# A change to a kernel

A Trainium2 kernel in raw Bass. Each change is traced through the code before it is run; then its result is given, and at the end why.

## The inputs

From the reference program:

~~~python
kernel_name = 'mk_recurrent_d1_jaxref_r4_062429'
_drawn_inputs = setup_inputs
def setup_inputs(seed: int=0):
    np.random.seed(seed)
    _w = jnp.asarray
    def _L0_attn_setup():
        import jax, jax.numpy as jnp
        import numpy as np
        DIM = 256
        NUM_HEADS = 16
        DIM_HEAD = DIM // NUM_HEADS
        NORM = DIM_HEAD ** (-0.5)
        key = jax.random.key(seed)
        k0, k1, k2, k3 = jax.random.split(key, 4)
        B, N = (2, 512)
        x = jax.random.normal(k0, (B, N, DIM), dtype=jnp.float32)
        Wq = jax.random.normal(k1, (NUM_HEADS, DIM_HEAD, DIM_HEAD), dtype=jnp.float32) * DIM_HEAD ** (-0.5)
        Wp = jax.random.normal(k2, (DIM, DIM), dtype=jnp.float32) * DIM ** (-0.5)
        bp = jax.random.normal(k3, (DIM,), dtype=jnp.float32) * 0.01
        return {'x': x, 'Wq': Wq, 'Wp': Wp, 'bp': bp}
    _L0_attn_in = _L0_attn_setup()
    def _L0_ffn_setup():
        import jax, jax.numpy as jnp
        import numpy as np
        import math
        BETA = 0.9
        THRESHOLD = 1.0
        NUM_STEPS = 5
        ALPHA = 2.0
        @jax.custom_vjp
        def spike_fn(u):
            return (u > 0).astype(u.dtype)
        def _spike_fwd(u):
            return (spike_fn(u), u)
        def _spike_bwd(u, g):
            s = jnp.pi / 2.0 * ALPHA * u
            return (g * (ALPHA / 2.0) / (1.0 + s * s),)
        spike_fn.defvjp(_spike_fwd, _spike_bwd)
        key = jax.random.key(seed)
        k1, k2, k3 = jax.random.split(key, 3)
        n_embd = 256
        x = jax.random.normal(k1, (4, 512, n_embd), dtype=jnp.float32)
        W_fc = jax.random.normal(k2, (4 * n_embd, n_embd), dtype=jnp.float32) / math.sqrt(n_embd)
        W_proj = jax.random.normal(k3, (n_embd, 4 * n_embd), dtype=jnp.float32) / math.sqrt(4 * n_embd)
        return {'x': x, 'W_fc': W_fc, 'W_proj': W_proj}
    _L0_ffn_in = _L0_ffn_setup()
    _d = {'L0_attn_x': _L0_attn_in['x'], 'L0_attn_Wq': _L0_attn_in['Wq'], 'L0_attn_Wp': _L0_attn_in['Wp'], 'L0_attn_bp': _L0_attn_in['bp'], 'L0_ffn_W_fc': _L0_ffn_in['W_fc'], 'L0_ffn_W_proj': _L0_ffn_in['W_proj']}
    _x0 = _d['L0_attn_x']
    _d['L0_attn_x'] = jax.random.normal(jax.random.fold_in(jax.random.key(seed), 1), (16, 1024, 256), dtype=_x0.dtype)
    del _x0
    return _d
def setup_inputs(seed=0):
    import zlib
    import numpy as np
    out = dict(_drawn_inputs(seed))
    spreads = {}
    factors = {'L0_attn_bp': 8.0}
    for name, (base, spread) in spreads.items():
        noise = np.random.default_rng([zlib.crc32(name.encode()), seed]).standard_normal(out[name].shape)
        drawn = base * np.exp(spread * noise) if base else spread * noise
        out[name] = jnp.asarray(drawn.astype(out[name].dtype))
    for name, factor in factors.items():
        out[name] = (out[name] * factor).astype(out[name].dtype)
    return out
~~~

## The kernel

This version passes the check below. Parts that the changes do not touch are left out, as marked.

~~~python
from contextlib import ExitStack
from concourse import mybir
FP32 = mybir.dt.float32
FP16 = mybir.dt.float16
BF16 = mybir.dt.bfloat16
INT32 = mybir.dt.int32
ALU = mybir.AluOpType
ACT = mybir.ActivationFunctionType
AX = mybir.AxisListType
B, N, D = 16, 1024, 256
H, DH = 16, 16
F = 4 * D
P = 128
TT = N // P
KD = D // P
KF = F // P
HALF = 512
NH = N // HALF
G = 4
NG = H // G
UNITS = NH * NG
STEPS = UNITS * TT
STRIP = P // G
ROUND = 2
LAG = 4
BLOCKS = {i: 1 for i in range(8)}
SHARE = [1] * 8
LAP = 2
BASES = (0, 64)
ROWS = 64 + 49
LN_EPS = 1e-5
BETA, THRESHOLD, SPIKE_STEPS = 0.9, 1.0, 5
QS = 1024.0
SCORE_SCALE = 4.0 / (QS * QS)
TWO_CROW = 0x6C006C00
CROW = 4096.0
SHIFT = 15.5
R2MAX = 130.0
XS = 1024.0
WS = 4096.0
HS = 64.0
RS = 1024.0
WMAX = 15.0
# ... lines 44 to 47 left out
        mem, spikes = np.float32(0), 0
        for _ in range(SPIKE_STEPS):
# ... lines 50 to 55 left out
        low, high = 0, int(np.float32(64.0).view(np.int32))
# ... lines 57 to 59 left out
        found.append(float(np.int32(high).view(np.float32)))
    return found
FC, Y, PROJ, XT, Q, C = "fc", "y", "proj", "xt", "q", "c"
COUNT = {FC: KF * NH, Y: TT // 2, PROJ: TT // 2, XT: KD * NH, Q: KD * NH, C: NH}
PREP = [(XT, k) for k in range(4)] + [(Q, k) for k in range(4)] + [(C, k) for k in range(2)]
TAIL = [(PROJ, k) for k in range(2, 4)]
BANK = {FC: [k % KF % 3 for k in range(16)], Y: [1, 2, 1, 2], PROJ: [2, 0, 2, 0], XT: [0, 0, 0, 0], Q: [2, 0, 1, 2], C: [1, 2]}
TERMS = ((0, 0), (0, 1), (1, 0))
PIECES = {FC: 6, Y: 48, PROJ: 12}
COLUMNS = {FC: 2, Y: 1, PROJ: 1}
PLAIN = {0: (Q, 0), 1: (Q, 1), 2: (Q, 2), 3: (Q, 3), 5: (C, 0), 6: (C, 1)}
def prep_groups(exact):
    return [group for group in PREP if not (exact and group[0] == C)]
def prep_bank(n):
    return n % 3
def stretches(first, last):
    return (0, 0, 22, 46, 64) if first else (0, 15, 30, 45, 60) if last else (0, 15, 32, 50, 64)
def streams(first, last):
    early = [[(0, FC, k) for k in range(1, 8)] + [(-1, PROJ, 2), (-1, PROJ, 3)],
             [(0, FC, k) for k in range(8)] + [(-1, PROJ, 2)]]
    second = [[(0, Y, 0), (0, FC, 8), (0, Y, 1)], [(-1, PROJ, 3), (0, Y, 1), (0, Y, 0)]]
    if first:
        early = [[], []]
        second = [[(0, Y, 0), (0, Y, 1), (0, FC, 8)], [(0, Y, 1), (0, Y, 0), None]]
    return [(early, [12] * 9), (second, [48, 48, 12] if first else [60, 48]),
            ([[(0, FC, k) for k in range(9, 16)] + [(0, PROJ, 0), (0, PROJ, 1)], [(0, FC, k) for k in range(8, 16)] + [(0, PROJ, 0)]], [12] * 9),
            ([[(0, Y, 2), None if last else (1, FC, 0), (0, Y, 3)], [(0, PROJ, 1), (0, Y, 3), (0, Y, 2)]], [60, 48])]
def slot_starts(begin, end, lengths):
    share = [SHARE[i % TT] for i in range(begin, end)]
    at, slot, starts = 0, begin, []
    for n, length in enumerate(lengths):
        goal = (at + length) / sum(lengths) * sum(share)
        upto = slot + 1
        while upto < end - (len(lengths) - n - 1) and sum(share[:upto - begin]) + SHARE[upto % TT] / 2 <= goal:
            upto += 1
        upto = end if n == len(lengths) - 1 else upto
        own = share[slot - begin:upto - begin]
        starts += [(at + length * sum(own[:i]) / sum(own), slot + i) for i in range(upto - slot)]
        at, slot = at + length, upto
    return starts
def plan(first, last, exact):
    slots, ends = [[] for _ in range(STEPS)], {}
    begins = stretches(first, last)
    for n, (pair, lengths) in enumerate(streams(first, last)):
        if not pair[0]:
            continue
        starts = slot_starts(begins[n], begins[n + 1], lengths)
        pieces = []
# ... lines 108 to 118 left out
        for at, rows, group, i in sorted(pieces):
# ... lines 120 to 128 left out
            if i == PIECES[kind] - 1 and later:
                ends[group] = slot + 0.99
        if last:
            continue
        whole = []
        if n == 1:
            whole = [(XT, k, (12 if first else 18) + k) for k in range(4)]
        if n == 2:
            at = [index for start, index in starts for half in range(9) if abs(start - 12 * half) < 1e-6]
            whole = [(kind, k, at[half]) for half, (kind, k) in PLAIN.items()]
        for kind, k, slot in whole:
            if not (exact and kind == C):
                slots[slot].append((1, kind, k, None, 0, True, True))
                ends[(1, kind, k)] = slot + 0.98
    if exact:
        for pieces in slots:
# ... lines 145 to 147 left out
        ends[group] = -1.0 + 0.1 * group[2]
    return ahead, slots, ends
def placed(first, last, at):
    usual, own = stretches(False, False), stretches(first, last)
    n = max(n for n in range(4) if usual[n] <= at)
    return own[n] + (at - usual[n]) * (own[n + 1] - own[n]) / (usual[n + 1] - usual[n])
# ... lines 154 to 161 left out
        self.pv_done = sem(f"{way}_pv_done")
        self.exp_done = sem(f"{way}_exp_done")
# ... lines 164 to 179 left out
        self.acct_set = sem(f"{way}_acct_set")
# ... lines 181 to 192 left out
        self.vones_set = sem(f"{way}_vones_set")
# ... lines 194 to 201 left out
def build(nc, x, wq_t, wq_e, wp_s, bp, wfc_t, wfc_rows, wproj_t, consts, q_scratch, c_scratch, q_own_scratch,
# ... lines 203 to 207 left out
    with ctx:
        def sb(name, shape, dtype):
            return ctx.enter_context(nc.sbuf_tensor(name, shape, dtype))
        def sem(name):
            return ctx.enter_context(nc.semaphore(name))
# ... lines 213 to 237 left out
        v_ones = sb("v_ones", [P, TT, H, STRIP], FP32)
        NE = 4 * ROUND
# ... lines 240 to 248 left out
        def halves(tensor):
            flat = tensor[:, :, :].rearrange("p a b -> p (a b)").bitcast(FP16)
            return flat.rearrange("p (s a b) -> p s a b", s=2, a=tensor.shape[1])
# ... lines 252 to 267 left out
        scores = [ctx.enter_context(nc.psum_tensor(f"scores{i}", [P, 2, HALF], FP32)) for i in range(2)]
        acc = ctx.enter_context(nc.psum_tensor("acc", [P, HALF], FP32))
        aux = [ctx.enter_context(nc.psum_tensor(f"aux{i}", [P, HALF], FP32)) for i in range(3)]
# ... lines 271 to 287 left out
        def wait(eng, semaphore, value):
            if not (isinstance(value, int) and value <= 0):
                eng.wait_ge(semaphore, value)
        def wait_apart(eng, semaphore, value):
            wait(eng, semaphore, value)
            eng.nop(nofuse=True)
# ... lines 294 to 297 left out
        def batches(eng, body):
            body(0, 0, True, False)
            with nc.Fori(1, B - LAP, LAP, engines=(eng.engine,), hint_back_edge=True) as b:
                for n in range(LAP):
                    body(b + n, (1 + n) % 2, False, False)
            body(B - 1, (B - 1) % 2, False, True)
# ... lines 304 to 366 left out
                def load_again(b, half):
                    wait(sp, s.out_done, b * 32 + 16 * half)
                    sp.dma_start(x_out[:, :, :], x_v[b, :, 4 * half:4 * half + 4, :]).then_inc(s.x_again, 16)
# ... lines 370 to 398 left out
                def body(b, parity, first, last):
                    if exact:
                        place_max(b)
                    elif last:
                        load_checks()
                    if not last:
                        load_x(b + 1)
                    if not first:
                        store_out(b - 1, 1)
                    load_again(b, 0)
                    if last:
                        if not exact:
                            collect_bound()
                        store_out(b, 0)
                        load_again(b, 1)
                        return
                    store_q(b + 1)
                    for g in range(NG - 1):
                        load_stack(b + 1, g)
                    store_out(b, 0)
                    load_again(b, 1)
                    load_stack(b + 1, NG - 1)
# ... lines 421 to 426 left out
        def _(pe):
            def run(s, exact):
# ... lines 429 to 454 left out
                def half_ready(b, kind, k):
                    return s.half_done[kind], b * COUNT[kind] + (k + 1 - (KF if kind == FC else 0))
                def whole_group(b, parity, kind, k, bank):
                    half = k // KF if kind == FC else k // 2
                    cols = slice(half * HALF, (half + 1) * HALF)
                    if kind == FC:
                        f = k % KF
                        for part in range(KD):
                            if exact:
                                ins = nc.tensor.matmul(bank[:, :], w_fc[:, part, f * P:(f + 1) * P], xn_t[parity][:, part, cols],
                                                       start=part == 0, stop=part == KD - 1)
                            else:
                                ins = product(bank[:, :], lambda x: w_fc16[:, x, part, f * P:(f + 1) * P],
                                              lambda x: xn_t16[parity][:, x, part, cols], part == 0, part == KD - 1)
                    elif kind == Y:
                        for t in range(2):
                            col = (2 * k + t) % 4 * P
                            for f in range(KF):
                                if t == 0:
                                    pe.wait_ge(s.h_set, b * 16 + (8 * half + f + 1))
                                ins = nc.tensor.matmul(bank[:, t * D:(t + 1) * D], h_t[:, f, col:col + P], w_proj[:, f, :],
                                                       start=f == 0, stop=f == KF - 1)
                    elif kind == PROJ:
                        pe.wait_ge(s.res_set, b * 8 + (4 * half + 4))
                        for t in range(2):
                            col = (2 * k + t) % 4 * P
                            for pair in range(2):
                                if exact:
                                    ins = nc.tensor.matmul(bank[:, t * D:(t + 1) * D], res[:, half, pair, col:col + P], w_p[:, pair, :],
                                                           start=pair == 0, stop=pair == 1)
                                else:
                                    ins = product(bank[:, t * D:(t + 1) * D], lambda x: res16[:, x, half, pair, col:col + P],
                                                  lambda x: w_p16[:, x, pair, :], pair == 0, pair == 1)
                    elif kind == XT:
                        chunk = k % 2
                        pe.wait_ge(s.xn_set, b * 8 + (4 * half + 4))
                        for t in range(4):
                            ins = nc.tensor.transpose(bank[:, t * P:(t + 1) * P],
                                                      x_tok[:, 4 * half + t, chunk * P:(chunk + 1) * P], ident)
                    elif kind == Q:
                        chunk = k % 2
                        pe.wait_ge(s.xnt_set, b * 4 + (k + 1))
                        if exact:
                            ins = nc.tensor.matmul(bank[:, :], w_q[:, chunk, :], xn_t[parity][:, chunk, cols], start=True, stop=True)
                        else:
                            ins = product(bank[:, :], lambda x: w_q16[:, x, chunk, :], lambda x: xn_t16[parity][:, x, chunk, cols])
                    else:
                        pe.wait_ge(s.sq_set, b * 4 + (2 * k + 2))
                        for chunk in range(KD):
                            ins = nc.tensor.matmul(bank[0:H, :], head_sum[:, chunk, :], q_sq[:, chunk, k * HALF:(k + 1) * HALF],
                                                   start=chunk == 0, stop=chunk == KD - 1)
                    ins.then_inc(s.pe_done[kind], 1)
                def pv(b, i):
                    unit, j = i // TT, i % TT
                    half, g = unit // NG, unit % NG
                    if j == 0:
                        wait(pe, s.acct_set, b * 8 + unit)
                        if half == 0:
                            pe.wait_ge(s.vones_set, b * 4 + (g + 1))
                    pe.wait_ge(s.exp_done, b * 128 + (2 * i + 2))
                    for n in range(G):
                        tile = (2 * i + n // 2) % NE
                        ins = nc.tensor.matmul(acc[STRIP * n:STRIP * (n + 1), :], v_ones[:, j, G * g + n, :],
                                               e[:, tile, n % 2, :], start=j == 0, stop=j == TT - 1)
                    ins.then_inc(s.pv_done, 1)
                def row_maxima(b):
                    for g in range(NG):
                        pe.wait_ge(s.stack_in[g], b * 64 + 64)
                    for i in range(H * TT):
                        head, t = i // TT, i % TT
                        base = BASES[head % 2]
                        if i >= 2:
                            pe.wait_ge(s.max_set, b * 129 + (i - 1))
                        for half in range(NH):
                            ins = nc.tensor.matmul(scores[i % 2][:, half, :],
                                                   q_rows[t // 4][base:base + DH, head // 2, t % 4 * P:(t % 4 + 1) * P],
                                                   q_rows[half][base:base + DH, head // 2, :], start=True, stop=True)
                        ins.then_inc(s.max_scored, 1)
                    pe.wait_ge(s.max_set, b * 129 + 128)
                    nc.tensor.transpose(scores[0][:, 0, 0:P], row_max[:, :, :].rearrange("p h t -> p (h t)"), ident) \
                        .then_inc(s.max_t, 1)
                    pe.wait_ge(s.max_in, b * 64 + 64)
                def score(bank, head, half, j):
# ... lines 538 to 543 left out
                    return nc.tensor.matmul(bank, pick_max[base:base + 33, :], q_rows[half][base:base + 33, at, :], start=False, stop=True)
                def score_tile(b, tile):
                    unit, j = tile // (2 * TT), tile // 2 % TT
                    half, g = unit // NG, unit % NG
                    if tile % (2 * TT) == 0 and half == 0 and not exact:
                        pe.wait_ge(s.stack_in[g], b * 224 + 224)
                    wait(pe, s.exp_done, b * 128 + (tile - 1))
                    for n in range(2):
                        ins = score(scores[tile % 2][:, n, :], G * g + 2 * (tile % 2) + n, half, j)
                    ins.then_inc(s.scored, 1)
# ... lines 554 to 575 left out
                def body(b, parity, first, last):
# ... lines 577 to 586 left out
                    def bank_free(group):
# ... lines 588 to 592 left out
                        return aux[bank]
                    def side(piece):
                        offset, kind, k, rows, i, begins, ends = piece
                        if begins and i == 0:
                            if first and not exact and (kind, k) == (Y, 0):
                                pe.wait_ge(proj_split, 2)
                            if first and not exact and (kind, k) == (PROJ, 0):
                                pe.wait_ge(wp_split, 2)
                            bank_free(piece[:3])
                        bank = aux[BANK[kind][k]]
                        if rows is None:
                            whole_group(b + offset, (parity + offset) % 2, kind, k, bank)
                            return
                        if ends and i == 0:
                            pe.wait_ge(*half_ready(b + offset, kind, k))
                        ins = half_piece(b + offset, (parity + offset) % 2, kind, k, rows, i, begins, ends, bank)
                        if ends and i == PIECES[kind] - 1:
                            ins.then_inc(s.pe_done[kind], 1)
                        if begins and i == PIECES[kind] - 1:
                            ins.then_inc(s.half_done[kind], 1)
                    if first and not exact:
                        pe.wait_ge(fc_split, 2)
                    for group in ahead:
                        bank = bank_free(group)
                        whole_group(b, parity, group[1], group[2], bank)
                    if first and not exact:
                        pe.wait_ge(wp_split, 3)
                    for i in range(STEPS):
                        for n in range(i - LAG, i - LAG + BLOCKS.get(i % TT, 0)):
                            if n >= 0:
                                pv(b, n)
                            elif not first:
                                pv(b - 1, STEPS + n)
                        if i % TT in BLOCKS:
                            score_tile(b, 2 * i)
                            if BLOCKS[i % TT] == 2:
                                score_tile(b, 2 * i + 1)
                        for piece in slots[i]:
                            side(piece)
                        if BLOCKS.get(i % TT) == 2:
                            score_tile(b, 2 * i + 2)
                        else:
                            score_tile(b, 2 * i + 1)
                batches(pe, body)
                for i in range(STEPS - LAG, STEPS):
                    pv(B - 1, i)
                for (kind, k), free in zip(TAIL, ((s.y_set, B * 4), (s.s_set, (B - 1) * 4 + 2))):
                    pe.wait_ge(*free)
                    whole_group(B - 1, (B - 1) % 2, kind, k, aux[BANK[kind][k]])
            run(bounded, False)
            in_general(pe, run)
        @block.scalar
        def _(act):
            def run(s, exact):
                def x_hi(k, bank):
                    chunk, half = k % 2, k // 2
                    act.wait_ge(s.pe_done[XT], k + 1)
                    nc.scalar.activation(xn_t16[0][:, 0, chunk, half * HALF:(half + 1) * HALF], bank[:, :], ACT.Copy,
                                         scale=XS).then_inc(s.xhi_set, 1)
                def tanh(b, k):
                    act.wait_ge(s.cnt_link, b * 20 + (k + 1) * 5)
                    nc.scalar.activation(y_sb[:, k % 2, :], cnt[:, k, :], ACT.Tanh, scale=0.5 / SPIKE_STEPS).then_inc(s.th_set, 1)
                if not exact:
                    act.wait_ge(wq_in, H * 16)
                    nc.scalar.activation(w_q16[:, 0, :, :], w_q[:, :, :], ACT.Copy, scale=WS).then_inc(wq_split, 1)
                if not exact:
                    for k in range(4):
                        x_hi(k, aux[prep_bank(k)])
                if not exact:
                    act.wait_ge(fc_staged, 16)
                    nc.scalar.activation(w_fc16[:, 0, :, :], fc_stage, ACT.Copy, scale=WS).then_inc(fc_split, 1)
                else:
                    act.wait_ge(folded, 2)
                    nc.scalar.activation(w_p[:, :, :], fold_bank, ACT.Copy).then_inc(fold_again, 1)
                def relu_ahead(k):
                    act.wait_ge(s.pe_done[FC], k + 1)
                    wait(act, s.h_set, k - 1)
                    nc.scalar.activation(r[:, k % 2, :], aux[BANK[FC][k]][:, :], ACT.Relu, scale=HS ** 0.5 / (XS * WS)).then_inc(s.relu_set, 1)
                if not exact:
                    act.wait_ge(folded, 1)
                    nc.scalar.activation(w_p16[:, 0, :, :], fold_bank, ACT.Copy, scale=WS).then_inc(wp_split, 1)
                    for k in range(KF):
                        relu_ahead(k)
                        if k == 1:
                            act.wait_ge(proj_staged, 16)
                            nc.scalar.activation(w_proj16[:, 0, :, :], proj_stage, ACT.Copy, scale=WS).then_inc(proj_split, 1)
                def body(b, parity, first, last):
                    tasks = [(0, 42), (1, 50)]
                    if not first:
                        tasks = [(-2, 8), (-1, 20)] + tasks
                    after = [(k, int(placed(first, last, at))) for k, at in tasks]
                    for i in range(STEPS):
                        for tile in range(2 * i, 2 * i + 2):
                            act.wait_ge(s.scored, b * 128 + (tile + 1))
                            wait(act, s.pv_done, b * 64 + (i - NE // 2 + 1))
                            nc.scalar.activation(e[:, tile % NE, :, :], scores[tile % 2][:, :, :], ACT.Exp,
                                                 scale=4.0 if exact else SCORE_SCALE).then_inc(s.exp_done, 1)
                        for k, at in after:
                            if at == i:
                                tanh(b - (k < 0), k % 4)
                batches(act, body)
                for k in range(2, 4):
                    tanh(B - 1, k)
            run(bounded, False)
            in_general(act, run)
        @block.vector
        def _(dve):
# ... lines 700 to 707 left out
            def run(s, exact):
                def ln_stats(b, t):
                    if t == 0:
                        dve.wait_ge(s.x_in, b * 16 + 16)
                        wait(dve, s.xn_set, b * 8)
                    nc.vector.bn_stats(stats[:, t, :], x_tok[:, t, :]).then_inc(s.stat_set, 1)
                    if t == TT - 1:
                        wait_apart(dve, s.rstd_set, b)
                        wait_apart(dve, s.stat_set, b * 8 + 8)
                        for u in range(TT):
                            nc.vector.bn_aggr(mean_var[:, u, :], stats[:, u, :]).then_inc(s.aggr_set, 1)
                def ln_apply(b, t):
                    dve.wait_ge(s.rstd_set, b + 1)
                    nc.vector.tensor_scalar(x_tok[:, t, :], x_tok[:, t, :], mean_var[:, t, 0:1], rstd[:, t:t + 1],
# ... lines 722 to 777 left out
                def relu(b, k, bank, ahead):
                    if not ahead:
                        dve.wait_ge(s.pe_done[FC], b * 16 + (k + 1))
                        wait(dve, s.h_set, b * 16 + (k - 1))
                        nc.vector.tensor_scalar(r[:, k % 2, :], bank[:, :], 0.0, 1.0 if exact else HS ** 0.5 / (XS * WS),
                                                ALU.max, ALU.mult).then_inc(s.relu_set, 1)
                    if exact:
                        return
                    wait(dve, s.pe_done[Y], b * 4 + (2 * (k // KF)))
                    dve.wait_ge(s.relu_set, b * 16 + (k + 1))
                    nc.vector.scalar_tensor_tensor(h_t16[:, 0, k % KF, :], bank[:, :], HS ** 0.5 / (XS * WS), r[:, k % 2, :],
                                                   ALU.mult, ALU.mult).then_inc(s.hhi_set, 1)
                def spikes(b, k, levels):
                    if levels[0] == 0:
                        dve.wait_ge(s.y_set, b * 4 + (k + 1))
                    link = b * 20 + k * 5
                    for n in levels:
# ... lines 795 to 798 left out
                        nc.vector.scalar_tensor_tensor(cnt[:, k, :], y_sb[:, k % 2, :], thresholds[n], cnt[:, k, :],
                                                       ALU.is_ge, ALU.add).then_inc(s.cnt_link, 1)
                def gate(b, k):
                    dve.wait_ge(s.th_set, b * 4 + (k + 1))
                    nc.vector.scalar_tensor_tensor(cnt[:, k, :], y_sb[:, k % 2, :], 1.0, cnt[:, k, :], ALU.add, ALU.mult).then_inc(s.gate_set, 1)
                def take_sums(b, unit):
                    wait(dve, s.scaled_set, b * 8 + unit)
                    if unit % 2 == 0:
                        wait(dve, s.res_set, b * 8 + unit)
                    dve.wait_ge(s.pv_done, b * 64 + (unit + 1) * TT)
                    nc.vector.transpose(acc_t[:, :, :].rearrange("p c r -> p (c r)"), acc[:, :]).then_inc(s.acct_set, 1)
                def normalise(b, unit):
                    own, sums = (slice(DH, STRIP), 0) if unit % 2 else (slice(0, DH), DH)
                    dve.wait_ge(s.acct_set, b * 8 + (unit + 1))
                    nc.vector.reciprocal(recip[:, :, :], acc_t[:, :, sums:sums + 1]).then_inc(s.recip_set, 1)
                    dve.wait_ge(s.recip_set, b * 8 + (unit + 1))
                    nc.vector.tensor_tensor(scaled_t[:, :, own], acc_t[:, :, own],
                                            recip[:, :, :].broadcast_to((P, HALF // STRIP, DH)), ALU.mult).then_inc(s.scaled_set, 1)
                def split_sums(b, pair):
                    wait(dve, s.pe_done[PROJ], (b - 1) * 4 + (2 * (pair // 2) + 2))
                    dve.wait_ge(s.scaled_set, b * 8 + (2 * pair + 2))
                    if exact:
# ... lines 821 to 834 left out
                def add_bias(b, k, bank):
                    dve.wait_ge(s.pe_done[PROJ], b * 4 + (k + 1))
                    wait(dve, s.comb_set, b * 4 + k)
                    for t in range(2):
                        here = slice(t * D, (t + 1) * D)
# ... lines 840 to 854 left out
                def row_maxima(b):
                    wait(dve, s.max_t, b)
                    for i in range(H * TT):
                        dve.wait_ge(s.max_scored, b * 128 + (i + 1))
                        nc.vector.tensor_reduce(row_max[:, i // TT, i % TT:i % TT + 1],
                                                scores[i % 2][:, :, :].rearrange("p a n -> p (a n)"), AX.X, ALU.max) \
                            .then_inc(s.max_set, 1)
                    dve.wait_ge(s.max_t, b + 1)
                    wait(dve, s.max_out, b * 16)
                    nc.vector.tensor_scalar(row_max_t, scores[0][:, 0, 0:P], -1.0, None, ALU.mult).then_inc(s.max_set, 1)
# ... lines 865 to 916 left out
                def body(b, parity, first, last):
# ... lines 918 to 920 left out
                    tasks = []
                    def usual(at):
                        return placed(first, last, at)
                    for (offset, kind, k), at in ends.items():
# ... lines 925 to 935 left out
                        if kind == C:
                            tasks.append((at, c_rows, (b + 1, k, bank)))
                    if not first:
                        for k in range(2, 4):
                            tasks.append((0.001 * k, y_out, (b - 1, k, aux[BANK[Y][k]])))
                        tasks += [(usual(at), task, args) for at, task, args in (
                            (0.9, spikes, (b - 1, 2, (0, 1))), (5.4, spikes, (b - 1, 2, (2, 3, 4))), (10.5, gate, (b - 1, 2)),
                            (16.2, spikes, (b - 1, 3, (0, 1))), (17.7, spikes, (b - 1, 3, (2, 3, 4))), (22.6, gate, (b - 1, 3)),
                            (15.6, combine, (b - 1, 2)), (23.6, combine, (b - 1, 3)))]
                    tasks += [(usual(at), task, args) for at, task, args in (
                        (37.3, spikes, (b, 0, (0, 1))), (39.4, spikes, (b, 0, (2, 3, 4))), (45.3, gate, (b, 0)),
                        (41.3, spikes, (b, 1, (0, 1))), (45.6, spikes, (b, 1, (2, 3, 4))), (52.5, gate, (b, 1)),
                        (50.6, combine, (b, 0)), (53.0, combine, (b, 1)))]
                    if last:
                        for k in range(2, 4):
                            tasks.append((60.5 + (k - 2), spikes, (b, k, range(SPIKE_STEPS))))
                    if not last:
                        stats_at, apply_at = (2.3, 7.6) if first else (7.2, 12.6)
                        for t in range(TT):
                            tasks.append((stats_at + 0.5 * t, ln_stats, (b + 1, t)))
                            tasks.append((apply_at + 0.5 * t, ln_apply, (b + 1, t)))
                    elif not exact:
                        tasks.append((usual(28.0), reduce_bounds, ()))
                        tasks.append((usual(39.0), set_flag, ()))
                    if first and not exact:
                        tasks.append((-0.85, split_fold, ()))
                        tasks.append((-0.65, split_lo, (w_proj16, proj_stage, proj_split)))
                    for unit in range(-1, UNITS - 1):
                        of, which = (b, unit) if unit >= 0 else (b - 1, UNITS - 1)
                        at = TT * unit + TT + LAG - 1 + 0.42
                        if unit >= 0 or not first:
                            tasks.append((at, take_sums, (of, which)))
                            tasks.append((at + 0.01, normalise, (of, which)))
                            if which % 2:
                                wait_for = 2.9 if unit == 1 else 0.6
                                tasks.append((at + wait_for, split_sums, (of, which // 2)))
                                tasks.append((at + wait_for + 0.01, turn_sums, (of, which // 2)))
                    for _, task, args in sorted(tasks, key=lambda task: task[0]):
                        task(*args)
                batches(dve, body)
                for k in range(2, 4):
# ... lines 977 to 987 left out
        def _(pool):
            nc.gpsimd.memset(v_ones[:, :, :, :], 1.0).then_inc(v_set, 1)
            pool.wait_ge(v_set, 1)
            nc.gpsimd.memset(key_row[1], TWO_CROW).then_inc(v_set, 1)
            pool.wait_ge(v_set, 2)
            def run(s, exact):
                def inv_std(b):
                    wait(pool, s.xn_set, b * 8)
                    wait_apart(pool, s.aggr_set, b * 8 + 8)
                    nc.gpsimd.tensor_scalar(var_eps[:, :], mean_var[:, :, 1], LN_EPS, None, ALU.add).then_inc(s.veps_set, 1)
                    pool.wait_ge(s.veps_set, b + 1)
                    nc.gpsimd.tensor_tensor(rstd[:, :], var_eps[:, :], minus_half[:, :], ALU.pow).then_inc(s.rstd_set, 1)
                def square_q(b, k):
                    chunk, half = k % 2, k // 2
                    cols = slice(half * HALF, (half + 1) * HALF)
                    pool.wait_ge(s.qhi_set, b * 4 + (k + 1))
                    wait(pool, s.pe_done[C], b * 2)
                    nc.gpsimd.tensor_tensor(q_sq[:, chunk, cols], q_hi[:, chunk, cols], q_hi[:, chunk, cols], ALU.mult).then_inc(s.sq_set, 1)
                def place_v(b, g):
                    wait(pool, s.pv_done, (b - 1) * 64 + (NG + g + 1) * TT)
                    wait_apart(pool, s.xn_set, b * 8 + 8)
                    at = 16 * (g % 2)
                    nc.gpsimd.tensor_copy(v_ones[:, :, G * g:G * g + G, at:at + DH],
                                          x_tok[:, :, G * g * DH:(G * g + G) * DH].rearrange("p t (h e) -> p t h e", h=G)).then_inc(s.vones_set, 1)
                def square_h(b, k):
                    f = k % KF
                    pool.wait_ge(s.relu_set, b * 16 + (k + 1))
                    wait(pool, s.pe_done[Y], b * 4 + (2 * (k // KF)))
                    tile = r[:, k % 2, :]
                    if exact:
                        nc.gpsimd.tensor_tensor(h_t[:, f, :], tile, tile, ALU.mult).then_inc(s.h_set, 1)
                        return
                    wait(pool, s.h_set, b * 16 + k)
                    nc.gpsimd.tensor_tensor(r_squared[:, :], tile, tile, ALU.mult).then_inc(s.rsq_set, 1)
                    pool.wait_ge(s.hhi_set, b * 16 + (k + 1))
                    pool.wait_ge(s.rsq_set, b * 16 + (k + 1))
                    nc.gpsimd.tensor_tensor(h_t16[:, 1, f, :], r_squared[:, :], h_t16[:, 0, f, :], ALU.subtract).then_inc(s.h_set, 1)
                def square_weights():
                    pool.wait_ge(checks_in, 2 * 16)
                    pool.wait_ge(s.q_out, B * 64)
                    pool.wait_ge(s.sq_set, B * 4)
                    for squares, w in ((fc_rows[:, :, :], fc_rows[:, :, :]), (proj_again[:, :, :], proj_again[:, :, :]),
                                       (wq_squares, w_q[:, :, :].rearrange("p k f -> p (k f)"))):
                        nc.gpsimd.tensor_tensor(squares, w, w, ALU.mult).then_inc(squared, 1)
                pool.wait_ge(w_set, 3)
                inv_std(0)
                if not exact:
# ... lines 1035 to 1038 left out
                def body(b, parity, first, last):
                    _, _, ends = plan(first, last, exact)
                    tasks = []
                    for (offset, kind, k), at in ends.items():
                        if kind == FC:
                            tasks.append((at, square_h, (b, k)))
                        if kind == Q and not exact:
                            tasks.append((at, square_q, (b + 1, k)))
                    if not last:
                        tasks.append((6.2 if first else 11.2, inv_std, (b + 1,)))
                        tasks += [(TT * (NG + g + 1) + LAG - 1 + 0.42, place_v, (b + 1, g)) for g in range(NG)]
                    elif not exact:
                        tasks.append((placed(first, last, 18.0), square_weights, ()))
                    for _, task, args in sorted(tasks, key=lambda task: task[0]):
                        task(*args)
                batches(pool, body)
            run(bounded, False)
            in_general(pool, run)
def kernel(L0_attn_x, L0_attn_Wq, L0_attn_Wp, L0_attn_bp, L0_ffn_W_fc, L0_ffn_W_proj):
# ... lines 1058 to 1077 left out
    args = {k: nc.dram_tensor(k, v.shape, FP32, kind="ExternalInput").ap() for k, v in arrays.items()}
    q_scratch = nc.dram_tensor("q_scratch", (H, 2, DH, N), FP16, kind="Internal").ap()
    c_scratch = nc.dram_tensor("c_scratch", (H, N), FP16, kind="Internal").ap()
    q_own_scratch = nc.dram_tensor("q_own_scratch", (H, DH, N), FP32, kind="Internal").ap()
    max_scratch = nc.dram_tensor("max_scratch", (P, P), FP32, kind="Internal").ap()
    bound_scratch = nc.dram_tensor("bound_scratch", (P, 1), FP32, kind="Internal").ap()
    out = nc.dram_tensor("out", (B, N, D), FP32, kind="ExternalOutput").ap()
# ... lines 1085 to 1089 left out
~~~

## The check

Each version is built for the chip and then run in the instruction-level simulator with its race detector on. The run must end, and the outputs must be finite and agree with the reference within bounds. A version can fail by a data race, a semaphore race, a deadlock, NaN or inf, wrong values, a read of memory that it has not written, or a refusal by the build. The simulator fills memory that was never written with NaN and refuses most reads of bytes that still belong to an earlier tile.

## Change 1, to the kernel above

~~~diff
--- before.py
+++ after.py
@@ -22,9 +22,9 @@
 STEPS = UNITS * TT
 STRIP = P // G
 ROUND = 2
-LAG = 4
-BLOCKS = {i: 1 for i in range(8)}
-SHARE = [1] * 8
+LAG = 7
+BLOCKS = {0: 3, 3: 4, 7: 3, 10: 3, 13: 3}
+TURNS = [(2 * TT * unit + at, length) for unit in range(UNITS) for at, length in BLOCKS.items()]
 LAP = 2
 BASES = (0, 64)
 ROWS = 64 + 49
@@ -63,17 +63,17 @@
 COUNT = {FC: KF * NH, Y: TT // 2, PROJ: TT // 2, XT: KD * NH, Q: KD * NH, C: NH}
 PREP = [(XT, k) for k in range(4)] + [(Q, k) for k in range(4)] + [(C, k) for k in range(2)]
 TAIL = [(PROJ, k) for k in range(2, 4)]
-BANK = {FC: [k % KF % 3 for k in range(16)], Y: [1, 2, 1, 2], PROJ: [2, 0, 2, 0], XT: [0, 0, 0, 0], Q: [2, 0, 1, 2], C: [1, 2]}
+BANK = {FC: [k % KF % 3 for k in range(16)], Y: [1, 2, 1, 2], PROJ: [2, 0, 2, 0], XT: [0, 0, 2, 0], Q: [1, 2, 0, 1], C: [2, 0]}
 TERMS = ((0, 0), (0, 1), (1, 0))
 PIECES = {FC: 6, Y: 48, PROJ: 12}
 COLUMNS = {FC: 2, Y: 1, PROJ: 1}
-PLAIN = {0: (Q, 0), 1: (Q, 1), 2: (Q, 2), 3: (Q, 3), 5: (C, 0), 6: (C, 1)}
+PLAIN = [(XT, 2), (XT, 3), (Q, 0), (Q, 1), (Q, 2), (Q, 3), (C, 0), (C, 1)]
 def prep_groups(exact):
     return [group for group in PREP if not (exact and group[0] == C)]
 def prep_bank(n):
     return n % 3
 def stretches(first, last):
-    return (0, 0, 22, 46, 64) if first else (0, 15, 30, 45, 60) if last else (0, 15, 32, 50, 64)
+    return (0, 0, 12, 29, 40) if first else (0, 9, 18, 27, 36) if last else (0, 9, 20, 30, 40)
 def streams(first, last):
     early = [[(0, FC, k) for k in range(1, 8)] + [(-1, PROJ, 2), (-1, PROJ, 3)],
              [(0, FC, k) for k in range(8)] + [(-1, PROJ, 2)]]
@@ -85,20 +85,14 @@
             ([[(0, FC, k) for k in range(9, 16)] + [(0, PROJ, 0), (0, PROJ, 1)], [(0, FC, k) for k in range(8, 16)] + [(0, PROJ, 0)]], [12] * 9),
             ([[(0, Y, 2), None if last else (1, FC, 0), (0, Y, 3)], [(0, PROJ, 1), (0, Y, 3), (0, Y, 2)]], [60, 48])]
 def slot_starts(begin, end, lengths):
-    share = [SHARE[i % TT] for i in range(begin, end)]
     at, slot, starts = 0, begin, []
     for n, length in enumerate(lengths):
-        goal = (at + length) / sum(lengths) * sum(share)
-        upto = slot + 1
-        while upto < end - (len(lengths) - n - 1) and sum(share[:upto - begin]) + SHARE[upto % TT] / 2 <= goal:
-            upto += 1
-        upto = end if n == len(lengths) - 1 else upto
-        own = share[slot - begin:upto - begin]
-        starts += [(at + length * sum(own[:i]) / sum(own), slot + i) for i in range(upto - slot)]
+        upto = max(slot + 1, begin + round((at + length) / sum(lengths) * (end - begin)))
+        starts += [(at + length * i / (upto - slot), slot + i) for i in range(upto - slot)]
         at, slot = at + length, upto
     return starts
 def plan(first, last, exact):
-    slots, ends = [[] for _ in range(STEPS)], {}
+    slots, ends = [[] for _ in TURNS], {}
     begins = stretches(first, last)
     for n, (pair, lengths) in enumerate(streams(first, last)):
         if not pair[0]:
@@ -132,10 +126,10 @@
             continue
         whole = []
         if n == 1:
-            whole = [(XT, k, (12 if first else 18) + k) for k in range(4)]
+            whole = [(XT, k, (8 if first else 12) + k) for k in range(2)]
         if n == 2:
             at = [index for start, index in starts for half in range(9) if abs(start - 12 * half) < 1e-6]
-            whole = [(kind, k, at[half]) for half, (kind, k) in PLAIN.items()]
+            whole = [(kind, k, at[half]) for half, (kind, k) in enumerate(PLAIN)]
         for kind, k, slot in whole:
             if not (exact and kind == C):
                 slots[slot].append((1, kind, k, None, 0, True, True))
@@ -504,19 +498,24 @@
                             ins = nc.tensor.matmul(bank[0:H, :], head_sum[:, chunk, :], q_sq[:, chunk, k * HALF:(k + 1) * HALF],
                                                    start=chunk == 0, stop=chunk == KD - 1)
                     ins.then_inc(s.pe_done[kind], 1)
-                def pv(b, i):
-                    unit, j = i // TT, i % TT
-                    half, g = unit // NG, unit % NG
-                    if j == 0:
-                        wait(pe, s.acct_set, b * 8 + unit)
-                        if half == 0:
-                            pe.wait_ge(s.vones_set, b * 4 + (g + 1))
-                    pe.wait_ge(s.exp_done, b * 128 + (2 * i + 2))
-                    for n in range(G):
-                        tile = (2 * i + n // 2) % NE
-                        ins = nc.tensor.matmul(acc[STRIP * n:STRIP * (n + 1), :], v_ones[:, j, G * g + n, :],
-                                               e[:, tile, n % 2, :], start=j == 0, stop=j == TT - 1)
-                    ins.then_inc(s.pv_done, 1)
+                def sums(b, at, upto):
+                    while at < upto:
+                        step, low = at // 2, at % 2
+                        high = 2 if at // 2 == (at + 1) // 2 and at + 1 < upto else low + 1
+                        unit, j = step // TT, step % TT
+                        half, g = unit // NG, unit % NG
+                        if j == 0 and low == 0:
+                            wait(pe, s.acct_set, b * 8 + unit)
+                            if half == 0:
+                                pe.wait_ge(s.vones_set, b * 4 + (g + 1))
+                        pe.wait_ge(s.exp_done, b * 128 + (2 * step + 2))
+                        cols = slice(low * HALF // 2, high * HALF // 2)
+                        for n in range(G):
+                            tile = (2 * step + n // 2) % NE
+                            ins = nc.tensor.matmul(acc[STRIP * n:STRIP * (n + 1), cols], v_ones[:, j, G * g + n, :], e[:, tile, n % 2, cols],
+                                                   start=j == 0 and low == 0, stop=j == TT - 1 and high == 2)
+                        ins.then_inc(s.pv_done, high - low)
+                        at += high - low
                 def row_maxima(b):
                     for g in range(NG):
                         pe.wait_ge(s.stack_in[g], b * 64 + 64)
@@ -617,25 +616,23 @@
                         whole_group(b, parity, group[1], group[2], bank)
                     if first and not exact:
                         pe.wait_ge(wp_split, 3)
-                    for i in range(STEPS):
-                        for n in range(i - LAG, i - LAG + BLOCKS.get(i % TT, 0)):
-                            if n >= 0:
-                                pv(b, n)
-                            elif not first:
-                                pv(b - 1, STEPS + n)
-                        if i % TT in BLOCKS:
-                            score_tile(b, 2 * i)
-                            if BLOCKS[i % TT] == 2:
-                                score_tile(b, 2 * i + 1)
-                        for piece in slots[i]:
+                    for (at, length), pieces in zip(TURNS, slots):
+                        if at >= LAG:
+                            sums(b, at - LAG, at - LAG + length)
+                        elif not first:
+                            sums(b - 1, 2 * STEPS + at - LAG, 2 * STEPS + at - LAG + length)
+                        score_tile(b, at)
+                        score_tile(b, at + 1)
+                        early = len(pieces) if length == 3 else len(pieces) * 3 // 5
+                        for piece in pieces[:early]:
                             side(piece)
-                        if BLOCKS.get(i % TT) == 2:
-                            score_tile(b, 2 * i + 2)
-                        else:
-                            score_tile(b, 2 * i + 1)
+                        score_tile(b, at + 2)
+                        for piece in pieces[early:]:
+                            side(piece)
+                        if length == 4:
+                            score_tile(b, at + 3)
                 batches(pe, body)
-                for i in range(STEPS - LAG, STEPS):
-                    pv(B - 1, i)
+                sums(B - 1, 2 * STEPS - LAG, 2 * STEPS)
                 for (kind, k), free in zip(TAIL, ((s.y_set, B * 4), (s.s_set, (B - 1) * 4 + 2))):
                     pe.wait_ge(*free)
                     whole_group(B - 1, (B - 1) % 2, kind, k, aux[BANK[kind][k]])
@@ -677,18 +674,18 @@
                             act.wait_ge(proj_staged, 16)
                             nc.scalar.activation(w_proj16[:, 0, :, :], proj_stage, ACT.Copy, scale=WS).then_inc(proj_split, 1)
                 def body(b, parity, first, last):
-                    tasks = [(0, 42), (1, 50)]
+                    tasks = [(0, 27), (1, 33)]
                     if not first:
-                        tasks = [(-2, 8), (-1, 20)] + tasks
-                    after = [(k, int(placed(first, last, at))) for k, at in tasks]
-                    for i in range(STEPS):
-                        for tile in range(2 * i, 2 * i + 2):
+                        tasks = [(-2, 4), (-1, 17)] + tasks
+                    after = [(k, int(placed(first, last, turn))) for k, turn in tasks]
+                    for turn, (at, length) in enumerate(TURNS):
+                        for tile in range(at, at + length):
                             act.wait_ge(s.scored, b * 128 + (tile + 1))
-                            wait(act, s.pv_done, b * 64 + (i - NE // 2 + 1))
+                            wait(act, s.pv_done, b * 128 + (2 * ((tile - NE) // 2) + 2))
                             nc.scalar.activation(e[:, tile % NE, :, :], scores[tile % 2][:, :, :], ACT.Exp,
                                                  scale=4.0 if exact else SCORE_SCALE).then_inc(s.exp_done, 1)
-                        for k, at in after:
-                            if at == i:
+                        for k, when in after:
+                            if when == turn:
                                 tanh(b - (k < 0), k % 4)
                 batches(act, body)
                 for k in range(2, 4):
@@ -805,7 +802,7 @@
                     wait(dve, s.scaled_set, b * 8 + unit)
                     if unit % 2 == 0:
                         wait(dve, s.res_set, b * 8 + unit)
-                    dve.wait_ge(s.pv_done, b * 64 + (unit + 1) * TT)
+                    dve.wait_ge(s.pv_done, b * 128 + (unit + 1) * 2 * TT)
                     nc.vector.transpose(acc_t[:, :, :].rearrange("p c r -> p (c r)"), acc[:, :]).then_inc(s.acct_set, 1)
                 def normalise(b, unit):
                     own, sums = (slice(DH, STRIP), 0) if unit % 2 else (slice(0, DH), DH)
@@ -939,35 +936,35 @@
                         for k in range(2, 4):
                             tasks.append((0.001 * k, y_out, (b - 1, k, aux[BANK[Y][k]])))
                         tasks += [(usual(at), task, args) for at, task, args in (
-                            (0.9, spikes, (b - 1, 2, (0, 1))), (5.4, spikes, (b - 1, 2, (2, 3, 4))), (10.5, gate, (b - 1, 2)),
-                            (16.2, spikes, (b - 1, 3, (0, 1))), (17.7, spikes, (b - 1, 3, (2, 3, 4))), (22.6, gate, (b - 1, 3)),
-                            (15.6, combine, (b - 1, 2)), (23.6, combine, (b - 1, 3)))]
+                            (0.3, spikes, (b - 1, 2, (0, 1))), (3.3, spikes, (b - 1, 2, (2, 3, 4))), (5.6, gate, (b - 1, 2)),
+                            (14.6, spikes, (b - 1, 3, (0, 1))), (15.6, spikes, (b - 1, 3, (2, 3, 4))), (18.6, gate, (b - 1, 3)),
+                            (9.6, combine, (b - 1, 2)), (19.2, combine, (b - 1, 3)))]
                     tasks += [(usual(at), task, args) for at, task, args in (
-                        (37.3, spikes, (b, 0, (0, 1))), (39.4, spikes, (b, 0, (2, 3, 4))), (45.3, gate, (b, 0)),
-                        (41.3, spikes, (b, 1, (0, 1))), (45.6, spikes, (b, 1, (2, 3, 4))), (52.5, gate, (b, 1)),
-                        (50.6, combine, (b, 0)), (53.0, combine, (b, 1)))]
+                        (25.3, spikes, (b, 0, (0, 1))), (26.6, spikes, (b, 0, (2, 3, 4))), (28.6, gate, (b, 0)),
+                        (31.9, spikes, (b, 1, (0, 1))), (32.6, spikes, (b, 1, (2, 3, 4))), (34.6, gate, (b, 1)),
+                        (30.4, combine, (b, 0)), (35.2, combine, (b, 1)))]
                     if last:
                         for k in range(2, 4):
-                            tasks.append((60.5 + (k - 2), spikes, (b, k, range(SPIKE_STEPS))))
+                            tasks.append((36.6 + (k - 2), spikes, (b, k, range(SPIKE_STEPS))))
                     if not last:
-                        stats_at, apply_at = (2.3, 7.6) if first else (7.2, 12.6)
+                        (stats_at, stats_by), (apply_at, apply_by) = ((2.0, 0.4), (5.4, 0.35)) if first else ((4.4, 0.55), (9.3, 0.5))
                         for t in range(TT):
-                            tasks.append((stats_at + 0.5 * t, ln_stats, (b + 1, t)))
-                            tasks.append((apply_at + 0.5 * t, ln_apply, (b + 1, t)))
+                            tasks.append((stats_at + stats_by * t, ln_stats, (b + 1, t)))
+                            tasks.append((apply_at + apply_by * t, ln_apply, (b + 1, t)))
                     elif not exact:
-                        tasks.append((usual(28.0), reduce_bounds, ()))
-                        tasks.append((usual(39.0), set_flag, ()))
+                        tasks.append((usual(17.0), reduce_bounds, ()))
+                        tasks.append((usual(24.0), set_flag, ()))
                     if first and not exact:
                         tasks.append((-0.85, split_fold, ()))
                         tasks.append((-0.65, split_lo, (w_proj16, proj_stage, proj_split)))
                     for unit in range(-1, UNITS - 1):
                         of, which = (b, unit) if unit >= 0 else (b - 1, UNITS - 1)
-                        at = TT * unit + TT + LAG - 1 + 0.42
+                        at = len(BLOCKS) * (unit + 1) + 1.4
                         if unit >= 0 or not first:
                             tasks.append((at, take_sums, (of, which)))
                             tasks.append((at + 0.01, normalise, (of, which)))
                             if which % 2:
-                                wait_for = 2.9 if unit == 1 else 0.6
+                                wait_for = {-1: 1.1, 1: 0.8, 3: 3.0, 5: 0.6}[unit]
                                 tasks.append((at + wait_for, split_sums, (of, which // 2)))
                                 tasks.append((at + wait_for + 0.01, turn_sums, (of, which // 2)))
                     for _, task, args in sorted(tasks, key=lambda task: task[0]):
@@ -1004,7 +1001,7 @@
                     wait(pool, s.pe_done[C], b * 2)
                     nc.gpsimd.tensor_tensor(q_sq[:, chunk, cols], q_hi[:, chunk, cols], q_hi[:, chunk, cols], ALU.mult).then_inc(s.sq_set, 1)
                 def place_v(b, g):
-                    wait(pool, s.pv_done, (b - 1) * 64 + (NG + g + 1) * TT)
+                    wait(pool, s.pv_done, (b - 1) * 128 + (NG + g + 1) * 2 * TT)
                     wait_apart(pool, s.xn_set, b * 8 + 8)
                     at = 16 * (g % 2)
                     nc.gpsimd.tensor_copy(v_ones[:, :, G * g:G * g + G, at:at + DH],
@@ -1045,10 +1042,10 @@
                         if kind == Q and not exact:
                             tasks.append((at, square_q, (b + 1, k)))
                     if not last:
-                        tasks.append((6.2 if first else 11.2, inv_std, (b + 1,)))
-                        tasks += [(TT * (NG + g + 1) + LAG - 1 + 0.42, place_v, (b + 1, g)) for g in range(NG)]
+                        tasks.append((5.0 if first else 8.6, inv_std, (b + 1,)))
+                        tasks += [(len(BLOCKS) * (NG + g + 1) + 1.4, place_v, (b + 1, g)) for g in range(NG)]
                     elif not exact:
-                        tasks.append((placed(first, last, 18.0), square_weights, ()))
+                        tasks.append((placed(first, last, 11.0), square_weights, ()))
                     for _, task, args in sorted(tasks, key=lambda task: task[0]):
                         task(*args)
                 batches(pool, body)
~~~

### Trace

1. The hunks, in order.
- Constants: `LAG` becomes 7 half-steps, `BLOCKS` has five turns per unit, and `TURNS` lists 40 turns.
- `BANK` of XT, Q and C, plus `PLAIN`, `stretches`, `slot_starts`, the size of `slots` and the XT places: aux banks 0 to 2.
- `pv` becomes `sums`: `acc`, `e`, `v_ones`, `pv_done`, `exp_done`, `acct_set`.
- PE loop and epilogue: `scores`, side pieces.
- ACT loop: `e` reuse, `pv_done`, places of `tanh`.
- DVE: `take_sums` threshold and task times.
- Pool: `place_v` threshold and task times.

2. Do the turns cover every tile? Starts in a unit are 0, 3, 7, 10, 13 with lengths 3, 4, 3, 3, 3: tiles 0-2, 3-6, 7-9, 10-12, 13-15. Eight units give 128 tiles. The loop issues `at`, `at + 1`, then `at + 2`, and `at + 3` only for length 4. Each tile is scored once, in order.

3. Does `sums` cover each half once? Turn 7 sums 0..2: step 0 whole, step 1 low. Turn 10 sums 3..5: step 1 high, step 2 whole. Turn 13 sums 6..8: step 3, step 4 low. Next turn 0 sums 9..11: step 4 high, step 5. Next turn 3 sums 12..15: steps 6 and 7. Turns 0 and 3 of batch b give 121..123 and 124..127 of b-1. The epilogue sums 121..127 of batch 15. Increments total 128 per batch, and first-batch negatives are skipped.

4. Could `start` on a half bank spoil the accumulation? Step j = 0 is always whole (turn 7), so `start` writes all 512 columns of each 32-partition strip. Step 7 is always whole too, so `stop` covers all columns. The halves fall at steps 1 and 4, with both flags false, on columns whose bits are set. The Trainium skill's PSUM page makes a matmul add there. Both operands use the same `cols`, 256 wide. Values are preserved.

5. Is `then_inc(s.pv_done, 2)` sound? The overview page of the Trainium skill says compute semaphores increment by 1. It does not say that a builder refuses 2, and nothing printed does. Monotone waits still hold, since only these ordered matmuls raise `pv_done`. A residual build risk remains.

6. Can ACT overwrite a live `e` tile? NE = 8. Tile 8 waits for 2, both halves of step 0. Tile 9 also waits for 2, tile 10 for 4, tile 127 for 120. Each value covers both halves of the step that used the old tile. Tile 0 of batch b waits for 128b-6, which is step 60 of b-1, the reader of tiles 120 and 121. Safe.

7. Do PE and ACT lock? Turn 13 needs exp_done 10 for step 4, with 13 tiles already scored. Exp of tile 9 needs pv_done 2, already issued. Turn 19 needs 16 with 19 scored; exp of tile 15 needs 8, and sums through 11 are issued. `score_tile` t waits for t-1 exps, and exp t-2 needs at most t-8 sums. No cycle.

8. Can `acc` be overwritten before its transpose? Unit u ends in turn index 5(u+1)+1. `take_sums` runs at 5(u+1)+1.4 and waits for (u+1)*16. The next unit's j = 0 is in turn index +2 and waits for `acct_set`. Earlier DVE tasks need pieces only through index +0. `place_v(b+1, g)` waits for b*128+(5+g)*16, the end of unit 4+g. For g = 3 it runs last in the Pool body and is released by turn 1 of the next PE body. Turn 0 there needs no later Pool square: relu 0 and 1 need h_set 16b-1 and 16b.

9. Are aux banks free in the third stretch? Half h ends FC 8+h in bank h%3 and begins its successor in (h+1)%3. The free bank is (h+2)%3: 2, 0, 1, 2, 0, 1, 2, 0. XT2, XT3, Q0-Q3, C0, C1 have 2, 0, 1, 2, 0, 1, 2, 0. Exact match. Turns 20..29 give `at` = 20, 21, 22, 23, 24, 26, 27, 28, 29, so every index exists.

10. Does XT in the second stretch collide with FC 8 in bank 0? For 9..20 with lengths 60 and 48, the first part is slots 9..14 starting at 0, 10, 20, 30, 40, 50. XT0 and XT1 go to slots 12 and 13. PROJ 3 ends by position 12, in slot 10. FC 8 follows Y 0 at position 48. If a piece goes to the last start not above its position, that is slot 13, and XT1 is appended behind it in the same bank; a wait for FC 8 to be emptied would then hang. The old plan put XT3 at 40-46.7 and FC 8 in the next slot. The mapping (lines 120 to 128) and `bank_free` are left out, so this stays open. In the first batch XT is at 8, 9 and FC 8 at 11, clear.

11. Do the task times respect producers? `ln_apply` t = 3 is at 10.8 before XT0 at 12; t = 7 at 12.8 before XT2 at 20. `inv_std` at 8.6 lies after stats at 8.25 and before 9.3. In the first batch: 4.8, 5.0, 5.4.

12. Spikes, tanh, gate run 3.3, 4, 5.6; 15.6, 17, 18.6; 26.6, 27, 28.6; 32.6, 33, 34.6. PROJ 0 begins at turn 28, or 25 in the first and last batches, and pair 1 is split at 24.4. PROJ 2 begins near turn 7, after pair 3 at 2.5. Unit 2 and 4 `take_sums` at 16.4 and 26.4 follow their splits at 12.2 and 24.4. All agree.

13. The riskiest new access is the partial write of `acc`, closed by step 0 always being whole in turn 7, and by `wait(pe, s.acct_set, b * 8 + unit)`. The open point is slot 13 and bank 0, a possible hang that depends on unprinted lines; the increment by 2 is smaller. All traced counts fit, so a pass is the likelier forecast, with a hang as the leading alternative.

Verdict before the run: it passes the check (chance of passing: 60 in 100).

### Result

The version deadlocked.

~~~text
DeadlockException: Deadlock detected!
simulate(): machine quiescent with 8 timeline(s) still parked — deadlock:
  Core 0: PE waits for DVE, DVE waits for PE.
  The program has branches, so an instruction said to be still to come may never run.
  Core 0: PE is stuck at I-3228 (EventSemaphore, just before kernel.py:486): bounded_hhi_set (Sem141) is 24 and must be >= 25. DVE I-20586 (TensorScalarPtr, kernel.py:785) adds 1 on each pass of its loop, and DVE is stuck in that loop at I-20804; 47 more instructions would add to it.
  Core 0: DVE is stuck at I-20804 (TensorScalarPtr, kernel.py:753): bounded_pe_xt (Sem177) is 9 and must be >= 10. PE I-3175 (Matmult, kernel.py:486) adds 1 on each pass of its loop, and PE is stuck in that loop at I-3228; 7 more instructions would add to it.
  Core 0: SP is stuck at I-26103 (FusedRegOps, just before kernel.py:360): bounded_comb_set (Sem155) is 3 and must be >= 4. DVE I-20753 (TensorTensor, kernel.py:850) adds 1 on each pass of its loop, and DVE is stuck in that loop at I-20804; 13 more instructions would add to it.
  Core 0: PL is stuck at I-25231 (RegisterAlu, just before kernel.py:1018): bounded_relu_set (Sem140) is 24 and must be >= 25. DVE I-20581 (TensorScalarPtr, kernel.py:779) adds 1 on each pass of its loop, and DVE is stuck in that loop at I-20804; 47 more instructions would add to it.
  ... the rest is left out
~~~

## Trying a fix

Step 10 found it: in batch 1 PE, before XT1 at line 486, needs `bounded_hhi_set` 25 (FC 8 emptied); DVE needs `bounded_pe_xt` 10 (XT1). XT0 and XT1 must precede FC 8's slot, so they move to 11 and 12.

~~~diff
--- before.py
+++ after.py
@@ -127,5 +127,5 @@
         whole = []
         if n == 1:
-            whole = [(XT, k, (8 if first else 12) + k) for k in range(2)]
+            whole = [(XT, k, (8 if first else 11) + k) for k in range(2)]
         if n == 2:
             at = [index for start, index in starts for half in range(9) if abs(start - 12 * half) < 1e-6]
~~~

XT1 at slot 12 is emptied at 12.98, before FC 8 opens bank 0, likely in slot 13. `ln_apply` of tile 3 at 10.8 precedes XT0 in slot 11. PROJ 3 has positions 0 to 12, so likely ends in slot 10 and frees the bank; that now leaves no spare slot. Batch 0 ran through the later stretches, but the middle and last batches beyond this point are unseen. A pass is likely. Chance of passing: 77 in 100.

The patched version passed the check.

The run confirms that opening bank 0 for XT 0 and XT 1 one turn earlier ends the deadlock, and that the remaining middle and last batches hid no second fault that the check finds; it was not run on a chip. The patch cures the fault and keeps the rest of the change. It gives up the likely spare turn between PROJ 3 and XT 0. The message shows that FC 8 comes before XT 1 in bank 0, since PE waits before XT 1 for a `bounded_hhi_set` of 25. That FC 8 opens in turn 13 remains an inference about left-out lines.

## Why change 1 failed

An engine cannot wait for a bank to be emptied while the work that lets it be emptied is still ahead in its own order. `streams` puts FC 8's other half at the head of the third stretch, turn 20. Before the change XT 3 sat in slot 21 and position 48 in slot 22, so XT came first. No timing breaks the cycle, so a chip would hang too (not run).

The trace in hindsight. Step 10 reached the fault: "XT1 is appended behind it in the same bank; a wait for FC 8 to be emptied would then hang". It then left the point open because lines were unprinted, and step 13 wrongly forecast a pass.

The printed constants do not prove the mapping, since lines 120 to 128 are left out, but they pointed at the danger. Step 10 noted that the old plan kept XT 3 one slot ahead of FC 8, and drew nothing from the difference. It also did not follow FC 8 onward: `streams` places its other half in the third stretch, so bank 0 cannot be emptied at turn 13.

Step 7's "No cycle" is about scores, `e` and sums, and it holds there; the cycle of the run lies between PE and DVE over bank 0. Step 5's doubt about an increment of 2 is no fault here: the patched version keeps it and passes.

To carry over. When a schedule is re-timed with hand-set places for whole groups, compute for each kind of batch which turn opens and which closes every split group in the same bank. A whole group placed between the two waits for an emptying that its own engine has yet to make possible.
